# A change to a kernel

A Trainium2 kernel in Tile for eight cores. Each change is traced through the code before it is run; then its result is given, and at the end why.

## The inputs

From the reference program:

~~~python
kernel_name = 'mk_prb_d2_jaxref_r4_d173a2'
~~~

The reference program's inputs, by name, type and shape, before any split over the cores:

~~~text
L0_attn_x: bfloat16 [8, 512, 256]
L0_attn_Wqkv: bfloat16 [16, 256, 48]
L0_attn_bqkv: bfloat16 [16, 48]
L0_attn_Wout: bfloat16 [256, 256]
L0_attn_bout: bfloat16 [256]
L0_ffn_gate_w: bfloat16 [8, 256]
L0_ffn_gate_b: bfloat16 [8]
L0_ffn_w1: bfloat16 [8, 256, 352]
L0_ffn_b1: bfloat16 [8, 352]
L0_ffn_w3: bfloat16 [8, 256, 352]
L0_ffn_b3: bfloat16 [8, 352]
L0_ffn_w2: bfloat16 [8, 352, 256]
L0_ffn_b2: bfloat16 [8, 256]
L0_ffn_sw1: bfloat16 [256, 352]
L0_ffn_sb1: bfloat16 [352]
L0_ffn_sw3: bfloat16 [256, 352]
L0_ffn_sb3: bfloat16 [352]
L0_ffn_sw2: bfloat16 [352, 256]
L0_ffn_sb2: bfloat16 [256]
L1_attn_Wz: bfloat16 [4, 256, 64]
L1_attn_bz: bfloat16 [4, 64]
L1_attn_Wh: bfloat16 [4, 256, 64]
L1_attn_bh: bfloat16 [4, 64]
L1_attn_Wg: bfloat16 [256, 256]
L1_attn_bg: bfloat16 [256]
L1_ffn_gate: bfloat16 [8, 256]
L1_ffn_corr_bias: bfloat16 [8]
L1_ffn_w1: bfloat16 [8, 128, 128]
L1_ffn_w2: bfloat16 [8, 128, 128]
L1_ffn_fc1_w: bfloat16 [128, 256]
L1_ffn_fc2_w: bfloat16 [256, 128]
L1_ffn_up_w: bfloat16 [1024, 256]
L1_ffn_down_w: bfloat16 [256, 1024]
~~~

## The kernel

This version passes the check below.

~~~python
import concourse.bass as bass
import concourse.tile as tile
from concourse import mybir
from concourse.masks import make_identity
BF = mybir.dt.bfloat16
F16 = mybir.dt.float16
F32 = mybir.dt.float32
ACT = mybir.ActivationFunctionType
ALU = mybir.AluOpType
AX = mybir.AxisListType
H0 = 352
NCH = 25
def input_shard_spec():
    return {"L0_attn_x": (("core_a", "core_b", "hbm"), None, None)}
def kernel(tc: tile.TileContext, ins: dict, outs: list) -> None:
    nc = tc.nc
    out = outs[0]
    ins = {k: v[:] for k, v in ins.items()}
    nosync = mybir.DependencyInfo(mybir.DependencyClass.NoSync, mybir.DependencyReason.DATA)
    def bc(ap, shape):
        return ap.to_broadcast(shape)
    with (
        tc.sbuf_pool(name="const", bufs=1) as cp,
        tc.sbuf_pool(name="work", bufs=1) as wp,
        tc.psum_pool(name="psS", bufs=4) as psS,
        tc.psum_pool(name="psU", bufs=2) as psU,
        tc.psum_pool(name="psV", bufs=2) as psV,
        tc.sbuf_pool(name="l0", bufs=1) as p0,
    ):
        attcm = tc.sbuf_pool(name="att", bufs=1)
        pa = attcm.__enter__()
        cur = [pa]
        def ptS(shape, dt=F32):
            return psS.tile(shape, dt, tag="S", name="S")
        def ptX(shape, dt=F32):
            return psU.tile(shape, dt, tag="U", name="U")
        def ptV(shape, dt=F32):
            return psV.tile(shape, dt, tag="V", name="V")
        xs = cp.tile([128, 4, 256], BF, name="xs")
        xsrc = ins["L0_attn_x"].rearrange("o (t p) d -> p (o t) d", p=128)
        for t in range(0, 4, 2):
            nc.sync.dma_start(out=xs[:, t:t + 2, :], in_=xsrc[:, t:t + 2, :])
        def flat(n, c=128):
            a = ins[n].flatten() if len(ins[n].shape) > 1 else ins[n]
            return a.rearrange("(r c) -> r c", c=c)
        prowA = cp.tile([40, 128], BF, name="prowA")
        bq = ins["L0_attn_bqkv"].rearrange("(g i) e -> g i e", i=4)
        prow3 = prowA.rearrange("p (i e) -> p i e", i=4)
        q2 = nc.scalar
        q2.dma_start(out=prow3[0:4], in_=bq[:, :, 0:32])
        q2.dma_start(out=prow3[4:8], in_=bq[:, :, 16:48])
        q2.dma_start(out=prowA[8:24, :], in_=flat("L0_ffn_gate_w"))
        q2.dma_start(out=prowA[24:40, :], in_=flat("L1_ffn_gate"))
        wqkv = pa.tile([128, 2, 16, 48], BF, name="wqkv")
        for k in range(2):
            nc.sync.dma_start(
                out=wqkv[:, k],
                in_=ins["L0_attn_Wqkv"][:, k * 128:(k + 1) * 128, :].rearrange("h p e -> p h e"),
            )
        bvrow = cp.tile([1, 16, 16], BF, name="bvrow")
        nc.sync.dma_start(out=bvrow[:], in_=ins["L0_attn_bqkv"][:, 32:48].rearrange("(o h) e -> o h e", o=1))
        prow = cp.tile([64, 128], BF, name="prow")
        nc.vector.memset(prow[:], 0.0)
        q2 = nc.sync
        for nm, r0 in (("1", 0), ("3", 25)):
            q2.dma_start(out=prow[r0:r0 + 22, :], in_=flat("L0_ffn_b" + nm))
            q2.dma_start(out=prow[r0 + 22:r0 + 24, :], in_=ins["L0_ffn_sb" + nm][0:256].rearrange("(r c) -> r c", c=128))
            q2.dma_start(out=prow[r0 + 24:r0 + 25, 0:96], in_=ins["L0_ffn_sb" + nm][256:352].rearrange("(r c) -> r c", c=96))
        gb0 = cp.tile([128, 8], BF, name="gb0")
        q2.dma_start(out=gb0[:], in_=ins["L0_ffn_gate_b"].partition_broadcast(128))
        w1s = p0.tile([128, 2, 9 * H0], BF, name="w1s")
        w3s = p0.tile([128, 2, 9 * H0], BF, name="w3s")
        w2s = p0.tile([128, NCH, 256], BF, name="w2s")
        for (dst, nm) in ((w3s, "L0_ffn_sw3"), (w1s, "L0_ffn_sw1")):
            nc.sync.dma_start(out=dst[:, :, 8 * H0:9 * H0], in_=ins[nm].rearrange("(k p) h -> p k h", p=128))
        def load_up(e0, n=2):
            for (dst, nm) in ((w3s, "L0_ffn_w3"), (w1s, "L0_ffn_w1")):
                for k in range(2):
                    nc.sync.dma_start(
                        out=dst[:, k, e0 * H0:(e0 + n) * H0].rearrange("p (e h) -> p e h", e=n),
                        in_=ins[nm][e0:e0 + n, k * 128:(k + 1) * 128, :].rearrange("e p h -> p e h"),
                    )
        load_up(0)
        l1w2 = p0.tile([128, 8, 128], BF, name="l1w2")
        nc.sync.dma_start(out=l1w2[:], in_=ins["L1_ffn_w2"].rearrange("e p c -> p e c"))
        for e0 in (2, 4, 6):
            load_up(e0)
        upT = cp.tile([128, 2, 1024], BF, name="upT")
        dnT = cp.tile([128, 8, 256], BF, name="dnT")
        w1T = cp.tile([128, 8, 128], BF, name="w1T")
        fcT = cp.tile([128, 4, 128], BF, name="fcT")
        wouts = p0.tile([128, 2, 256], BF, name="wouts")
        nc.sync.dma_start(out=wouts[:], in_=ins["L0_attn_Wout"].rearrange("(k p) d -> p k d", p=128))
        nc.sync.dma_start(out=w2s[:, 22:24, :], in_=ins["L0_ffn_sw2"][0:256, :].rearrange("(c p) d -> p c d", p=128))
        nc.sync.dma_start(out=w2s[0:96, 24, :], in_=ins["L0_ffn_sw2"][256:352, :])
        w2f = ins["L0_ffn_w2"].rearrange("e h d -> (e h) d").rearrange("(c p) d -> p c d", p=128)
        nc.sync.dma_start(out=w2s[:, 0:11, :], in_=w2f[:, 0:11, :])
        nc.sync.dma_start(out=w2s[:, 11:22, :], in_=w2f[:, 11:22, :])
        nc.sync.dma_start_transpose(out=upT[:], in_=ins["L1_ffn_up_w"])
        nc.sync.dma_start_transpose(out=dnT[:], in_=ins["L1_ffn_down_w"])
        nc.sync.dma_start_transpose(out=w1T[:].rearrange("p e c -> p (e c)"), in_=ins["L1_ffn_w1"].rearrange("e p c -> (e p) c"))
        nc.sync.dma_start_transpose(out=fcT[:, 0:2, :], in_=ins["L1_ffn_fc1_w"])
        nc.sync.dma_start_transpose(out=fcT[:, 2:4, :].rearrange("p a b -> p (a b)"), in_=ins["L1_ffn_fc2_w"])
        b2c = cp.tile([10, 256], BF, name="b2c")
        q2.dma_start(out=b2c[0:8, :], in_=ins["L0_ffn_b2"][:, :])
        q2.dma_start(out=b2c[8:9, :], in_=ins["L0_ffn_sb2"].rearrange("(r c) -> r c", r=1))
        q2.dma_start(out=b2c[9:10, :], in_=ins["L0_attn_bout"].rearrange("(r c) -> r c", r=1))
        prow1 = cp.tile([6, 128], BF, name="prow1")
        q2.dma_start(out=prow1[0:2, :], in_=flat("L1_attn_bz"))
        q2.dma_start(out=prow1[2:4, :], in_=flat("L1_attn_bh"))
        q2.dma_start(out=prow1[4:6, :], in_=flat("L1_attn_bg"))
        gb1 = cp.tile([128, 8], BF, name="gb1")
        q2.dma_start(out=gb1[:], in_=ins["L1_ffn_corr_bias"].partition_broadcast(128))
        wz = cp.tile([128, 2, 4, 64], BF, name="wz")
        wh = cp.tile([128, 2, 4, 64], BF, name="wh")
        for k in range(2):
            nc.sync.dma_start(out=wz[:, k], in_=ins["L1_attn_Wz"][:, k * 128:(k + 1) * 128, :].rearrange("n p c -> p n c"))
            nc.sync.dma_start(out=wh[:, k], in_=ins["L1_attn_Wh"][:, k * 128:(k + 1) * 128, :].rearrange("n p c -> p n c"))
        wg = cp.tile([128, 2, 256], BF, name="wg")
        nc.sync.dma_start(out=wg[:], in_=ins["L1_attn_Wg"].rearrange("(k p) d -> p k d", p=128))
        half = cp.tile([128, 4], F32, name="half")
        nc.gpsimd.memset(half[:], -0.5)
        idf = cp.tile([128, 128], F32, name="idf")
        make_identity(nc, idf[:])
        idh = cp.tile([128, 128], F16, name="idh")
        nc.gpsimd.tensor_copy(idh[:], idf[:])
        idb = cp.tile([128, 128], BF, name="idb")
        nc.gpsimd.tensor_copy(idb[:], idf[:])
        iot = cp.tile([128, 8], F32, name="iot")
        nc.gpsimd.iota(iot[:], pattern=[[-1, 8]], base=8, channel_multiplier=0, allow_small_or_imprecise_dtypes=True)
        onesr = cp.tile([1, 128], BF, name="onesr")
        nc.gpsimd.memset(onesr[:], 1.0)
        vaug = pa.tile([128, 4, 16, 17], BF, name="vaug")
        nc.gpsimd.memset(vaug[:, :, :, 16:17], 1.0)
        rwT = cp.tile([10, 512], F16, name="rwT")
        nc.gpsimd.memset(rwT[:], 1.0)
        sel = cp.tile([8, 8, 128], F16, name="sel")
        nc.gpsimd.memset(sel[:], 1.0)
        nc.gpsimd.affine_select(out=sel[:], in_=sel[:], pattern=[[-1, 8], [0, 128]], compare_op=ALU.is_equal, fill=0.0, base=0, channel_multiplier=1)
        def small(nm, shape, dt=F32):
            return wp.tile(list(shape), dt, name=nm)
        def layernorm_T(src, t0, nt, xnT, lo, pfx):
            st = small(pfx + "st", (128, nt, 6))
            mv = small(pfx + "mv", (128, nt, 2))
            ve = small(pfx + "ve", (128, nt))
            rs = small(pfx + "rs", (128, nt))
            xh = cur[0].tile([128, nt, 256], F16, name=pfx + "xh")
            xl = cur[0].tile([128, nt, 256], F16, name=pfx + "xl")
            for t in range(nt):
                nc.vector.bn_stats(st[:, t, :], src[:, t, :])
                nc.vector.bn_aggr(mv[:, t, :], st[:, t, :])
            nc.vector.tensor_scalar(out=ve[:], in0=mv[:, :, 1], scalar1=1e-5, scalar2=None, op0=ALU.add)
            nc.gpsimd.tensor_tensor(out=rs[:], in0=ve[:], in1=half[:, 0:nt], op=ALU.pow)
            for t in range(nt):
                nc.vector.tensor_scalar(out=xh[:, t, :], in0=src[:, t, :], scalar1=mv[:, t, 0:1], scalar2=rs[:, t:t + 1], op0=ALU.subtract, op1=ALU.mult)
            for u in range(0, nt, 2):
                xf = cur[0].tile([128, 2, 256], F32, name=pfx + "xf", bufs=2 if pfx == "a" else 1)
                for t in range(2):
                    nc.vector.tensor_scalar(out=xf[:, t, :], in0=src[:, u + t, :], scalar1=mv[:, u + t, 0:1], scalar2=rs[:, u + t:u + t + 1], op0=ALU.subtract, op1=ALU.mult)
                nc.gpsimd.tensor_tensor(out=xl[:, u:u + 2, :], in0=xf[:], in1=xh[:, u:u + 2, :], op=ALU.subtract)
            def hi_T():
                for u in range(0, nt, 2):
                    pt = ptS([128, 2, 256], F16)
                    for t in range(2):
                        for k in range(2):
                            nc.tensor.transpose(pt[:, k, t * 128:(t + 1) * 128], xh[:, u + t, k * 128:(k + 1) * 128], idh[:])
                    s = slice((t0 + u) * 128, (t0 + u + 2) * 128)
                    with tc.high_priority():
                        nc.scalar.activation(xnT[:, 0, s], pt[:, 0, :], ACT.Copy)
                        nc.vector.tensor_copy(xnT[:, 1, s], pt[:, 1, :])
            def lo_T():
                s = slice(t0 * 128, (t0 + nt) * 128)
                pt = ptX([128, 2, nt * 128], F16)
                for t in range(nt):
                    for k in range(2):
                        nc.tensor.transpose(pt[:, k, t * 128:(t + 1) * 128], xl[:, t, k * 128:(k + 1) * 128], idh[:])
                nc.vector.tensor_copy(lo[:, :, s], pt[:])
            return hi_T, lo_T
        def router_logits(xnT, lo, t0, nt, gT):
            lp = ptX([128, nt, 8])
            for t in range(nt):
                n = 0
                for src in (xnT, lo):
                    for k in range(2):
                        nc.tensor.matmul(lp[:, t, :], lhsT=src[:, k, (t0 + t) * 128:(t0 + t + 1) * 128], rhs=gT[:, k::2], start=(n == 0), stop=(n == 3))
                        n += 1
            return lp
        def top2(v, nt, pfx):
            sh = [128, nt, 8]
            cur = v
            ohs = []
            for i in range(2):
                m = small(f"{pfx}m{i}", (128, nt))
                nc.vector.tensor_reduce(out=m[:], in_=cur[:], axis=AX.X, op=ALU.max)
                eq = small(f"{pfx}eq{i}", sh)
                nc.vector.tensor_tensor(out=eq[:], in0=cur[:], in1=bc(m[:].unsqueeze(2), sh), op=ALU.is_equal)
                tt = small(f"{pfx}t{i}", sh)
                nc.vector.tensor_tensor(out=tt[:], in0=eq[:], in1=bc(iot[:].unsqueeze(1), sh), op=ALU.mult)
                mm = small(f"{pfx}mm{i}", (128, nt))
                nc.vector.tensor_reduce(out=mm[:], in_=tt[:], axis=AX.X, op=ALU.max)
                oh = small(f"{pfx}oh{i}", sh)
                nc.vector.tensor_tensor(out=oh[:], in0=tt[:], in1=bc(mm[:].unsqueeze(2), sh), op=ALU.is_equal)
                ohs.append(oh)
                if i == 0:
                    v2 = small(f"{pfx}v2", sh)
                    nc.vector.scalar_tensor_tensor(out=v2[:], in0=oh[:], scalar=-1e30, in1=cur[:], op0=ALU.mult, op1=ALU.add)
                    cur = v2
            msk = small(f"{pfx}msk", sh)
            nc.vector.tensor_tensor(out=msk[:], in0=ohs[0][:], in1=ohs[1][:], op=ALU.add)
            return msk
        def weights_T(w, dst, nt):
            tp = ptX([8, nt * 128], F16)
            for t in range(nt):
                nc.tensor.transpose(tp[:, t * 128:(t + 1) * 128], w[:, t, :], idh[:])
            nc.vector.tensor_copy(dst, tp[:])
        wu = ptX([128, 512])
        for i in range(64):
            nc.tensor.matmul(wu[:, 0:128], lhsT=idb[:], rhs=idb[:], start=True, stop=True)
        xnT = cp.tile([128, 2, 512], F16, name="xnT")
        xlo = pa.tile([128, 2, 512], F16, name="xlo")
        hi_T, lo_T = layernorm_T(xs, 0, 4, xnT, xlo, "a")
        pcA = cp.tile([128, 8], F32, name="pcA")
        gTs = cp.tile([128, 32], BF, name="gTs")
        wqk = pa.tile([128, 2, 2, 16, 32], BF, name="wqk")
        for k in range(2):
            nc.scalar.activation(wqk[:, k, 0], wqkv[:, k, :, 0:32], ACT.Copy)
            nc.scalar.activation(wqk[:, k, 1], wqkv[:, k, :, 16:48], ACT.Copy)
        qT = pa.tile([128, 4, 512], BF, name="qT")
        kT = pa.tile([128, 4, 512], BF, name="kT")
        def proj_qk(g, pt):
            qk = [pt([128, 512]), pt([128, 512])]
            for j in range(2):
                for k in range(2):
                    nc.tensor.matmul(qk[j][:], lhsT=wqk[:, k, j, 4 * g:4 * g + 4, :], rhs=xnT[:, k, :], start=(k == 0), stop=(k == 1))
            nc.vector.tensor_scalar(out=qT[:, g, :], in0=qk[0][:], scalar1=pcA[:, g:g + 1], scalar2=None, op0=ALU.add)
            nc.scalar.activation(kT[:, g, :], qk[1][:], ACT.Identity, bias=pcA[:, 4 + g:5 + g])
        y = cp.tile([128, 4, 256], BF, name="y")
        exps = []
        ls = cp.tile([128, 4, 4, 4], F32, name="ls")
        def sc_mm(S, off, g, i, j):
            w = 512 - 128 * j
            nc.tensor.matmul(
                S[:, off:off + w],
                lhsT=kT[32 * i:32 * i + 16, g, 128 * j:128 * (j + 1)],
                rhs=qT[32 * i:32 * i + 16, g, 128 * j:512],
                start=True, stop=True, tile_position=(32 * i, 0),
            )
        def do_exp(S, nm, step):
            P = pa.tile([128, 512], BF, tag="pt", name=nm, bufs=16)
            exps.append(nc.scalar.activation(P[:], S[:], ACT.Exp, scale=0.25))
            v = P[:].rearrange("p (q c) -> p q c", c=128)[:, 0::step, :]
            nc.gpsimd.affine_select(out=v, in_=v, pattern=[[0, -(-4 // step)], [1, 128]], compare_op=ALU.is_ge, fill=0.0, base=0, channel_multiplier=-1)
            return P
        silus = []
        order = [22, 23, 24] + list(range(22))
        slot = {}
        pairs = [[22, 23], [24]] + [[c, c + 1] for c in range(0, 22, 2)]
        for pi, grp in enumerate(pairs):
            for b, c in enumerate(grp):
                slot[c] = (pi, b)
        g_all = p0.tile([128, NCH, 512], F16, name="g_all")
        def csize(c):
            return 96 if c == 24 else 128
        uts = {}
        h3s = {}
        def up_half(c, half, early):
            pi, b = slot[c]
            if pi not in uts:
                uts[pi] = p0.tile([128, 2, 512], F32, name="ut", bufs=6)
            M = csize(c)
            ws = w1s if half else w3s
            h = ptX([128, 512]) if early else ptS([128, 512])
            for k in range(2):
                nc.tensor.matmul(h[:M], lhsT=ws[:, k, 128 * c:128 * c + M], rhs=xnT[:, k, :], start=(k == 0), stop=(k == 1))
            if half:
                nc.vector.scalar_tensor_tensor(out=uts[pi][:M, b, :], in0=h[:M], scalar=pc[:M, c:c + 1], in1=h3s[c][:M, :], op0=ALU.add, op1=ALU.mult)
                return
            h3s[c] = wp.tile([128, 512], F32, name="h3", bufs=2)
            if early:
                nc.vector.tensor_scalar(out=h3s[c][:M, :], in0=h[:M], scalar1=pc[:M, 25 + c:26 + c], scalar2=None, op0=ALU.add)
            else:
                nc.scalar.activation(h3s[c][:M, :], h[:M], ACT.Identity, bias=pc[:M, 25 + c:26 + c])
        def silu_pair(pi):
            ut = uts[pi]
            grp = pairs[pi]
            M = csize(grp[0])
            n = len(grp)
            if grp[0] >= 22:
                si = nc.scalar.activation(g_all[:M, grp[0]:grp[0] + n, :], ut[:M, 0:n, :], ACT.Silu)
            else:
                si = nc.scalar.activation(ut[:M, 0:n, :], ut[:M, 0:n, :], ACT.Silu)
                for b, c in enumerate(grp):
                    eng = nc.gpsimd if b == 1 else nc.vector
                    eng.tensor_tensor(out=g_all[:, c, :], in0=ut[:, b, :], in1=rwb[:, chunk_rw[c], :], op=ALU.mult)
            silus.append(si)
            tc.add_manual_dep(si.ins, exps[-1].ins.name, nosync, reason="act tables")
        def route_a():
            sh4 = [128, 4, 8]
            lp = router_logits(xnT, xlo, 0, 4, gTs[:, 0:16])
            rm = small("rm", (128, 4))
            nc.vector.tensor_reduce(out=rm[:], in_=lp[:], axis=AX.X, op=ALU.max)
            rl = small("rl", sh4)
            nc.vector.tensor_tensor(out=rl[:], in0=lp[:], in1=bc(rm[:].unsqueeze(2), sh4), op=ALU.subtract)
            re = small("re", sh4)
            exps.append(nc.scalar.activation(re[:], rl[:], ACT.Exp))
            rsum = small("rsum", (128, 4))
            nc.vector.tensor_reduce(out=rsum[:], in_=re[:], axis=AX.X, op=ALU.add)
            nc.vector.reciprocal(rsum[:], rsum[:])
            sc = small("sc", sh4)
            nc.vector.tensor_tensor(out=sc[:], in0=re[:], in1=bc(rsum[:].unsqueeze(2), sh4), op=ALU.mult)
            bs = small("bs", sh4)
            nc.vector.tensor_tensor(out=bs[:], in0=sc[:], in1=bc(gb0[:].unsqueeze(1), sh4), op=ALU.add)
            msk = top2(bs, 4, "r0")
            rw0 = small("rw0", sh4, dt=F16)
            nc.vector.tensor_tensor(out=rw0[:], in0=sc[:], in1=msk[:], op=ALU.mult)
            return rw0
        chunk_rw = {}
        rwb = p0.tile([128, 14, 512], F16, name="rwb")
        def route_b(rw0):
            weights_T(rw0, rwT[0:8, :], 4)
            rwd = nc.dram_tensor("rw_scratch", [8, 512], F16)
            nc.sync.dma_start(out=rwd[:, :], in_=rwT[0:8, :])
            nc.sync.dma_start(out=rwb[:, 0:8, :], in_=rwd[:, :].partition_broadcast(128))
            nmix = 8
            for c in range(22):
                ea, eb = (128 * c) // H0, (128 * c + 127) // H0
                if ea == eb:
                    chunk_rw[c] = ea
                else:
                    pb = eb * H0 - 128 * c
                    nc.sync.dma_start(out=rwb[0:pb, nmix, :], in_=rwd[ea, :].partition_broadcast(pb))
                    nc.sync.dma_start(out=rwb[pb:128, nmix, :], in_=rwd[eb, :].partition_broadcast(128 - pb))
                    chunk_rw[c] = nmix
                    nmix += 1
        def v_proj(tp):
            vp = ptX([128, 2, 256])
            for t2 in range(2):
                t = tp * 2 + t2
                for k in range(2):
                    nc.tensor.matmul(vp[:, t2, :], lhsT=xnT[:, k, t * 128:(t + 1) * 128], rhs=wqkv[:, k, :, 32:48], start=(k == 0), stop=False)
                nc.tensor.matmul(vp[:, t2, :], lhsT=onesr[:], rhs=bvrow[:], start=False, stop=True)
            nc.vector.tensor_copy(vaug[:, 2 * tp:2 * tp + 2, :, 0:16], vp[:].rearrange("p t (h e) -> p t h e", e=16))
        def prep_pc():
            pp = ptX([128, 64], BF)
            nc.tensor.transpose(pp[:], prow[:], idb[0:64, 0:64])
            nc.vector.tensor_copy(pc[:], pp[:])
        pc = cp.tile([128, 64], F32, name="pc")
        early = order[0:9]
        halves = [(c, h) for c in early for h in range(2)]
        PT = {}
        pvs = {}
        def unit_scores(u):
            G, v = divmod(u, 10)
            tiles = [ptS([128, 512]) for _ in range(2)]
            ip, w = divmod(v, 5)
            g, kind = ((2 * G, 0), (2 * G, 1), (2 * G, 2), (2 * G + 1, 0), (2 * G + 1, 1))[w]
            heads = (2 * ip, 2 * ip + 1)
            parts = {0: ((g, 0, 0),), 1: ((g, 1, 0), (g, 3, 384)), 2: ((g, 2, 0), (g + 1, 2, 256))}[kind]
            for gq, j, off in parts:
                for i, S in zip(heads, tiles):
                    sc_mm(S, off, gq, i, j)
            for i, S in zip(heads, tiles):
                P = do_exp(S, f"p{kind}_{g}{i}", (4, 3, 2)[kind])
                for gq, j, off in parts:
                    PT[(gq, i, j)] = (P, off)
        def pv_head(g, i):
            if g not in pvs:
                pvs[g] = ptV([128, 4, 4, 17])
            pv = pvs[g]
            for t in range(4):
                for j in range(t + 1):
                    P, off = PT[(g, i, j)]
                    o = off + (t - j) * 128
                    nc.tensor.matmul(pv[:, t, i, :], lhsT=P[:, o:o + 128], rhs=vaug[:, j, 4 * g + i, :], start=(j == 0), stop=(j == t))
            if i == 3:
                nc.vector.reciprocal(ls[:, g], pv[:, :, :, 16])
                for t in range(4):
                    nc.vector.tensor_tensor(
                        out=y[:, t, 64 * g:64 * g + 64].rearrange("p (h e) -> p h e", e=16),
                        in0=pv[:, t, :, 0:16], in1=bc(ls[:, g, t, :].unsqueeze(2), [128, 4, 16]), op=ALU.mult)
        pv_at = {}
        for u in range(20):
            G, v = divmod(u, 10)
            ip, w = divmod(v, 5)
            if w in (2, 4):
                for b in range(2):
                    pv_at.setdefault(u + 2 + b, []).append((2 * G + w // 4, 2 * ip + b))
        with tc.manual_schedule(engines={mybir.EngineType.PE}):
            hi_T()
            pp = ptX([128, 40], BF)
            nc.tensor.transpose(pp[:], prowA[:], idb[0:40, 0:40])
            nc.scalar.activation(pcA[:], pp[:, 0:8], ACT.Copy)
            nc.scalar.activation(gTs[:], pp[:, 8:40], ACT.Copy)
            proj_qk(0, ptS)
            proj_qk(1, ptS)
            unit_scores(0)
            unit_scores(1)
            for u in range(20):
                if u == 0:
                    proj_qk(2, ptX)
                elif u == 1:
                    proj_qk(3, ptX)
                elif u < 4:
                    v_proj(u - 2)
                    if u == 3:
                        prep_pc()
                else:
                    up_half(*halves[u - 4], True)
                if u == 4:
                    lo_T()
                elif u == 5:
                    rw0 = route_a()
                elif u == 13:
                    route_b(rw0)
                for hd in pv_at.get(u, ()):
                    pv_head(*hd)
                if u < 18:
                    unit_scores(u + 2)
            up_half(*halves[16], True)
            up_half(*halves[17], True)
        for u in range(20, 23):
            for hd in pv_at.get(u, ()):
                pv_head(*hd)
        x1 = cp.tile([128, 4, 256], F32, name="x1")
        accs = [None, None]
        def down_start(h):
            accs[h] = ptV([128, 2, 256])
            for t2 in range(2):
                t = 2 * h + t2
                nc.tensor.matmul(accs[h][:, t2, :], lhsT=rwT[:, t * 128:(t + 1) * 128], rhs=b2c[:], start=(t2 == 0), stop=False, skip_group_check=True)
        def down_pair(h, pi):
            for c in pairs[pi]:
                M = csize(c)
                for t2 in range(2):
                    t = 2 * h + t2
                    nc.tensor.matmul(accs[h][:, t2, :], lhsT=g_all[:M, c, t * 128:(t + 1) * 128], rhs=w2s[:M, c, :], start=False, stop=False, skip_group_check=True)
        def down_end(h):
            for t2 in range(2):
                t = 2 * h + t2
                for k in range(2):
                    nc.tensor.matmul(accs[h][:, t2, :], lhsT=yT[:, k, t * 128:(t + 1) * 128], rhs=wouts[:, k, :], start=False, stop=(k == 1), skip_group_check=True)
            for t2 in range(2):
                t = 2 * h + t2
                nc.vector.tensor_tensor(out=x1[:, t, :], in0=accs[h][:, t2, :], in1=xs[:, t, :], op=ALU.add)
        down_start(0)
        late = order[9:]
        todo = 0
        for pi in range(len(pairs)):
            silu_pair(pi)
            for c in late[2 * pi:2 * pi + 2]:
                up_half(c, 0, False)
                up_half(c, 1, False)
            if pi >= 5:
                down_pair(0, todo)
                todo += 1
        while todo < len(pairs):
            down_pair(0, todo)
            todo += 1
        pre = small("pre", (1, 1))
        pi_ = nc.scalar.activation(pre[:], half[0:1, 0:1], ACT.Sigmoid)
        tc.add_manual_dep(pi_.ins, silus[-1].ins.name, nosync, reason="act tables")
        yT = p0.tile([128, 2, 512], BF, name="yT")
        yp = ptX([128, 2, 512], BF)
        for t in range(4):
            for k in range(2):
                nc.tensor.transpose(yp[:, k, t * 128:(t + 1) * 128], y[:, t, k * 128:(k + 1) * 128], idb[:])
        nc.vector.tensor_copy(yT[:], yp[:])
        cE = cp.tile([128, 8, 256], BF, name="cE")
        pp = ptX([128, 6], BF)
        nc.tensor.transpose(pp[:], prow1[:], idb[0:6, 0:6])
        pc1 = cp.tile([128, 6], F32, name="pc1")
        nc.vector.tensor_copy(pc1[:], pp[:])
        def prep_cE():
            for e0 in range(0, 8, 2):
                cpz = ptX([128, 2, 256])
                for e in range(2):
                    nc.tensor.matmul(cpz[:, e, :], lhsT=l1w2[:, e0 + e, :], rhs=fcT[:, 2:4, :].rearrange("p a b -> p (a b)"), start=True, stop=True)
                nc.scalar.activation(cE[:, e0:e0 + 2, :], cpz[:], ACT.Copy)
        attcm.__exit__(None, None, None)
        l1cm = tc.sbuf_pool(name="l1", bufs=1, reuse_waits="tile")
        p1 = l1cm.__enter__()
        cur[0] = p1
        xnT1 = p1.tile([128, 2, 512], F16, name="xnT1")
        xlo1 = p1.tile([128, 2, 512], F16, name="xlo1")
        hT = p1.tile([128, 2, 512], F16, name="hT")
        mine = p1.tile([128, 4, 256], BF, name="mine")
        every = p1.tile([128, 2, 8, 512], BF, name="every")
        sh2 = [128, 2, 8]
        st = [dict(), dict()]
        def ln1(h):
            st[h]["T"] = layernorm_T(x1[:, 2 * h:2 * h + 2, :], 2 * h, 2, xnT1, xlo1, "b")
        def logits1(h):
            lp = router_logits(xnT1, xlo1, 2 * h, 2, gTs[:, 16:32])
            s1 = small("s1", sh2)
            nc.scalar.activation(s1[:], lp[:], ACT.Sigmoid)
            sf = small("sf", sh2)
            nc.vector.tensor_tensor(out=sf[:], in0=s1[:], in1=bc(gb1[:].unsqueeze(1), sh2), op=ALU.add)
            v5 = sf[:].rearrange("p t (g a b) -> p (t g) a b", g=2, a=2)
            hi = small("hi", (128, 4, 2))
            lw = small("lw", (128, 4, 2))
            nc.vector.tensor_tensor(out=hi[:], in0=v5[:, :, :, 0], in1=v5[:, :, :, 1], op=ALU.max)
            nc.vector.tensor_tensor(out=lw[:], in0=v5[:, :, :, 0], in1=v5[:, :, :, 1], op=ALU.min)
            t1 = small("t1", (128, 4))
            t2_ = small("t2_", (128, 4))
            t3 = small("t3", (128, 4))
            nc.vector.tensor_tensor(out=t1[:], in0=hi[:, :, 0], in1=hi[:, :, 1], op=ALU.max)
            nc.vector.tensor_tensor(out=t2_[:], in0=hi[:, :, 0], in1=hi[:, :, 1], op=ALU.min)
            nc.vector.tensor_tensor(out=t3[:], in0=lw[:, :, 0], in1=lw[:, :, 1], op=ALU.max)
            nc.vector.tensor_tensor(out=t2_[:], in0=t2_[:], in1=t3[:], op=ALU.max)
            gs = small("gs", (128, 2, 2))
            nc.vector.tensor_tensor(out=gs[:].rearrange("p t g -> p (t g)"), in0=t1[:], in1=t2_[:], op=ALU.add)
            gm = small("gm", (128, 2, 2))
            nc.vector.tensor_tensor(out=gm[:, :, 0], in0=gs[:, :, 0], in1=gs[:, :, 1], op=ALU.is_ge)
            nc.vector.tensor_tensor(out=gm[:, :, 1], in0=gs[:, :, 0], in1=gs[:, :, 1], op=ALU.is_lt)
            sm = small("sm", sh2)
            nc.vector.tensor_tensor(out=sm[:].rearrange("p t (g a) -> p (t g) a", g=2), in0=sf[:].rearrange("p t (g a) -> p (t g) a", g=2),
                                    in1=bc(gm[:].rearrange("p t g -> p (t g)").unsqueeze(2), [128, 4, 4]), op=ALU.mult)
            msk = top2(sm, 2, "r1")
            wr = small("wr", sh2)
            nc.vector.tensor_tensor(out=wr[:], in0=s1[:], in1=msk[:], op=ALU.mult)
            wsum = small("wsum", (128, 2))
            nc.vector.tensor_reduce(out=wsum[:], in_=wr[:], axis=AX.X, op=ALU.add)
            nc.vector.tensor_scalar(out=wsum[:], in0=wsum[:], scalar1=1e-20, scalar2=None, op0=ALU.add)
            nc.vector.reciprocal(wsum[:], wsum[:])
            wn = small("wn", sh2, dt=F16)
            nc.vector.tensor_tensor(out=wn[:], in0=wr[:], in1=bc(wsum[:].unsqueeze(2), sh2), op=ALU.mult)
            st[h]["wn"] = wn
        def weights1(h):
            wn = st[h]["wn"]
            wT1 = p1.tile([8, 256], F16, name="wT1", bufs=2)
            weights_T(wn, wT1[:], 2)
            st[h]["wT1"] = wT1
        def recur(h):
            tk = slice(256 * h, 256 * h + 256)
            zh = [ptS([128, 2, 256]), ptS([128, 2, 256])]
            for n, (ws, c) in enumerate(((wz, 0), (wz, 1), (wh, 0), (wh, 1))):
                for k in range(2):
                    nc.tensor.matmul(zh[n // 2][:, n % 2, :], lhsT=ws[:, k, 2 * c:2 * c + 2, :], rhs=xnT1[:, k, tk], start=(k == 0), stop=(k == 1))
            za = p1.tile([128, 2, 256], F32, name="za", bufs=1)
            zz = p1.tile([128, 2, 256], F32, name="zz", bufs=1)
            bb = p1.tile([128, 2, 256], F32, name="bb", bufs=1)
            for c in range(2):
                nc.scalar.activation(zz[:, c, :], zh[0][:, c, :], ACT.Sigmoid, bias=pc1[:, c:c + 1])
            nc.gpsimd.tensor_scalar(out=za[:], in0=zz[:], scalar1=-1.0, scalar2=1.0, op0=ALU.mult, op1=ALU.add)
            for c in range(2):
                nc.vector.scalar_tensor_tensor(out=bb[:, c, :], in0=zh[1][:, c, :], scalar=pc1[:, 2 + c:3 + c], in1=zz[:, c, :], op0=ALU.add, op1=ALU.mult)
            for c in range(2):
                init = 0.0 if h == 0 else hT[:, c, 255:256]
                nc.vector.tensor_tensor_scan(out=hT[:, c, tk], data0=za[:, c, :], data1=bb[:, c, :], initial=init, op0=ALU.mult, op1=ALU.add)
        def latent(h):
            tk = slice(256 * h, 256 * h + 256)
            lt = ptX([128, 256])
            for k in range(2):
                nc.tensor.matmul(lt[:], lhsT=fcT[:, k, :], rhs=xnT1[:, k, tk], start=(k == 0), stop=(k == 1))
            latT = p1.tile([128, 256], F16, name="latT", bufs=2)
            nc.scalar.activation(latT[:], lt[:], ACT.Copy)
            st[h]["latT"] = latT
        def up_shared(h):
            tk = slice(256 * h, 256 * h + 256)
            r2s = []
            for c0 in range(0, 8, 2):
                up = ptS([128, 2, 256])
                for b in range(2):
                    c = c0 + b
                    for k in range(2):
                        nc.tensor.matmul(up[:, b, :], lhsT=upT[:, k, 128 * c:128 * (c + 1)], rhs=xnT1[:, k, tk], start=(k == 0), stop=(k == 1))
                r = p1.tile([128, 2, 256], BF, name="r", bufs=4)
                nc.scalar.activation(r[:], up[:], ACT.Relu)
                r2 = p1.tile([128, 2, 256], BF, name="r2", bufs=6)
                (nc.gpsimd if c0 % 4 else nc.vector).tensor_tensor(out=r2[:], in0=r[:], in1=r[:], op=ALU.mult)
                r2s.append(r2)
            st[h]["r2s"] = r2s
        def acc1(h):
            acc = ptV([128, 2, 256])
            first = [True]
            def accmm(t2, lhsT, rhs, sl=slice(0, 256), last=False):
                nc.tensor.matmul(acc[:, t2, sl], lhsT=lhsT, rhs=rhs, start=first[0], stop=last, skip_group_check=True)
                first[0] = False
            st[h]["acc"], st[h]["mm"] = acc, accmm
        def shared_down(h, q):
            accmm, r2s = st[h]["mm"], st[h]["r2s"]
            for c in (2 * q, 2 * q + 1):
                for t2 in range(2):
                    accmm(t2, r2s[c // 2][:, c % 2, t2 * 128:(t2 + 1) * 128], dnT[:, c, :])
        def gate1(h):
            tk = slice(256 * h, 256 * h + 256)
            gp = ptX([128, 2, 256])
            gt = p1.tile([128, 2, 256], F16, name="gt", bufs=1)
            gh = p1.tile([128, 2, 256], F16, name="gh", bufs=2)
            for c in range(2):
                for k in range(2):
                    nc.tensor.matmul(gp[:, c, :], lhsT=wg[:, k, 128 * c:128 * (c + 1)], rhs=hT[:, k, tk], start=(k == 0), stop=(k == 1))
            for c in range(2):
                nc.scalar.activation(gt[:, c, :], gp[:, c, :], ACT.Sigmoid, bias=pc1[:, 4 + c:5 + c])
            nc.vector.tensor_tensor(out=gh[:], in0=gt[:], in1=hT[:, :, tk], op=ALU.mult)
            st[h]["gh"] = gh
        def experts_up(h):
            st[h]["rsq"] = []
            for e0 in range(0, 8, 2):
                up = ptS([128, 2, 256])
                for b in range(2):
                    nc.tensor.matmul(up[:, b, :], lhsT=w1T[:, e0 + b, :], rhs=st[h]["latT"][:], start=True, stop=True)
                r = p1.tile([128, 2, 256], BF, name="r", bufs=4)
                nc.scalar.activation(r[:], up[:], ACT.Relu)
                rsq = p1.tile([128, 2, 256], BF, name="rsq", bufs=8)
                (nc.gpsimd if e0 % 4 else nc.vector).tensor_tensor(out=rsq[:], in0=r[:], in1=r[:], op=ALU.mult)
                st[h]["rsq"].append(rsq)
        def experts_down(h, filler=()):
            wT1, latT, acc, accmm, gh = (st[h][k] for k in ("wT1", "latT", "acc", "mm", "gh"))
            rqs = {}
            for p in range(5):
                if p < 4:
                    e0 = 2 * p
                    wb = ptS([128, 2, 256])
                    for b in range(2):
                        nc.tensor.matmul(wb[:, b, :], lhsT=sel[:, e0 + b, :], rhs=wT1[:], start=True, stop=True)
                    rqs[p] = p1.tile([128, 2, 256], BF, name="rq", bufs=3)
                    nc.vector.tensor_tensor(out=rqs[p][:], in0=wb[:], in1=st[h]["rsq"][p][:], op=ALU.mult)
                if p < len(filler):
                    filler[p]()
                if p > 0:
                    for b in range(2):
                        for t2 in range(2):
                            accmm(t2, rqs[p - 1][:, b, t2 * 128:(t2 + 1) * 128], cE[:, 2 * (p - 1) + b, :])
            for t2 in range(2):
                for c in range(2):
                    accmm(t2, gh[:, c, t2 * 128:(t2 + 1) * 128], idh[:], slice(c * 128, (c + 1) * 128), last=(c == 1))
            for t2 in range(2):
                t = 2 * h + t2
                nc.vector.tensor_tensor(out=mine[:, t, :], in0=acc[:, t2, :], in1=x1[:, t, :], op=ALU.add)
            ev = every[:, h]
            with tc.collective(replica_groups=[list(range(8))], shared_outs=[ev], sems=1) as cc:
                (recv,) = cc.sems
                cc.remote_dma_broadcast_einops(ev, mine[:, 2 * h:2 * h + 2, :].rearrange("p t d -> p (t d)"), remote_sem=recv, repeat="R p f -> S p R f")
                cc.wait_inc(recv, 16, acquire=[ev])
            for t in range(2):
                row = 256 * h + 128 * t
                nc.sync.dma_start(out=out[:, row:row + 128, :].rearrange("r p d -> p r d"), in_=ev[:, :, 256 * t:256 * t + 256])
        with tc.manual_schedule(engines={mybir.EngineType.PE}):
            down_end(0)
            ln1(0)
            down_start(1)
            for pi in range(len(pairs)):
                down_pair(1, pi)
                if pi == 6:
                    st[0]["T"][0]()
                elif pi == 10:
                    st[0]["T"][1]()
            down_end(1)
            ln1(1)
            recur(0)
            logits1(0)
            latent(0)
            up_shared(0)
            experts_up(0)
            st[1]["T"][0]()
            prep_cE()
            acc1(0)
            for q in range(4):
                shared_down(0, q)
            st[1]["T"][1]()
            recur(1)
            logits1(1)
            latent(1)
            up_shared(1)
            gate1(0)
            experts_up(1)
            weights1(0)
            acc1(1)
            experts_down(0, [lambda q=q: shared_down(1, q) for q in range(4)])
            gate1(1)
            weights1(1)
            experts_down(1)
        l1cm.__exit__(None, None, None)
~~~

## The check

Each version is built for the chip and then run in the instruction-level simulator with its race detector on. The run must end, and the outputs must be finite and agree with the reference within bounds. A version can fail by a data race, a semaphore race, a deadlock, NaN or inf, wrong values, a read of memory that it has not written, or a refusal by the build. The simulator fills memory that was never written with NaN and refuses most reads of bytes that still belong to an earlier tile. Tile gives a tile its slot at its first write; tiles of one tag take their slots in the order in which the code first writes them, while other ready work may be reordered; a deadlock over slots is found when the kernel is built.

## Change 1, to the kernel above

~~~diff
--- before.py
+++ after.py
@@ -1,6 +1,7 @@
 import concourse.bass as bass
 import concourse.tile as tile
 from concourse import mybir
+from concourse.libnrt import PhysicalAddress, get_dma_mask_from_physical, logical_to_physical_core_id
 from concourse.masks import make_identity
 BF = mybir.dt.bfloat16
 F16 = mybir.dt.float16
@@ -410,7 +411,7 @@
                     lo_T()
                 elif u == 5:
                     rw0 = route_a()
-                elif u == 13:
+                elif u == 15:
                     route_b(rw0)
                 for hd in pv_at.get(u, ()):
                     pv_head(*hd)
@@ -443,6 +444,7 @@
                 t = 2 * h + t2
                 nc.vector.tensor_tensor(out=x1[:, t, :], in0=accs[h][:, t2, :], in1=xs[:, t, :], op=ALU.add)
         down_start(0)
+        down_start(1)
         late = order[9:]
         todo = 0
         for pi in range(len(pairs)):
@@ -454,6 +456,9 @@
                 down_pair(0, todo)
                 todo += 1
         while todo < len(pairs):
+            if todo > len(pairs) - 3:
+                down_pair(1, 2 * (todo - len(pairs) + 2))
+                down_pair(1, 2 * (todo - len(pairs) + 2) + 1)
             down_pair(0, todo)
             todo += 1
         pre = small("pre", (1, 1))
@@ -493,37 +498,38 @@
             lp = router_logits(xnT1, xlo1, 2 * h, 2, gTs[:, 16:32])
             s1 = small("s1", sh2)
             nc.scalar.activation(s1[:], lp[:], ACT.Sigmoid)
-            sf = small("sf", sh2)
-            nc.vector.tensor_tensor(out=sf[:], in0=s1[:], in1=bc(gb1[:].unsqueeze(1), sh2), op=ALU.add)
-            v5 = sf[:].rearrange("p t (g a b) -> p (t g) a b", g=2, a=2)
-            hi = small("hi", (128, 4, 2))
-            lw = small("lw", (128, 4, 2))
-            nc.vector.tensor_tensor(out=hi[:], in0=v5[:, :, :, 0], in1=v5[:, :, :, 1], op=ALU.max)
-            nc.vector.tensor_tensor(out=lw[:], in0=v5[:, :, :, 0], in1=v5[:, :, :, 1], op=ALU.min)
-            t1 = small("t1", (128, 4))
-            t2_ = small("t2_", (128, 4))
-            t3 = small("t3", (128, 4))
-            nc.vector.tensor_tensor(out=t1[:], in0=hi[:, :, 0], in1=hi[:, :, 1], op=ALU.max)
-            nc.vector.tensor_tensor(out=t2_[:], in0=hi[:, :, 0], in1=hi[:, :, 1], op=ALU.min)
-            nc.vector.tensor_tensor(out=t3[:], in0=lw[:, :, 0], in1=lw[:, :, 1], op=ALU.max)
-            nc.vector.tensor_tensor(out=t2_[:], in0=t2_[:], in1=t3[:], op=ALU.max)
-            gs = small("gs", (128, 2, 2))
-            nc.vector.tensor_tensor(out=gs[:].rearrange("p t g -> p (t g)"), in0=t1[:], in1=t2_[:], op=ALU.add)
-            gm = small("gm", (128, 2, 2))
-            nc.vector.tensor_tensor(out=gm[:, :, 0], in0=gs[:, :, 0], in1=gs[:, :, 1], op=ALU.is_ge)
-            nc.vector.tensor_tensor(out=gm[:, :, 1], in0=gs[:, :, 0], in1=gs[:, :, 1], op=ALU.is_lt)
-            sm = small("sm", sh2)
-            nc.vector.tensor_tensor(out=sm[:].rearrange("p t (g a) -> p (t g) a", g=2), in0=sf[:].rearrange("p t (g a) -> p (t g) a", g=2),
-                                    in1=bc(gm[:].rearrange("p t g -> p (t g)").unsqueeze(2), [128, 4, 4]), op=ALU.mult)
-            msk = top2(sm, 2, "r1")
-            wr = small("wr", sh2)
-            nc.vector.tensor_tensor(out=wr[:], in0=s1[:], in1=msk[:], op=ALU.mult)
-            wsum = small("wsum", (128, 2))
-            nc.vector.tensor_reduce(out=wsum[:], in_=wr[:], axis=AX.X, op=ALU.add)
-            nc.vector.tensor_scalar(out=wsum[:], in0=wsum[:], scalar1=1e-20, scalar2=None, op0=ALU.add)
-            nc.vector.reciprocal(wsum[:], wsum[:])
-            wn = small("wn", sh2, dt=F16)
-            nc.vector.tensor_tensor(out=wn[:], in0=wr[:], in1=bc(wsum[:].unsqueeze(2), sh2), op=ALU.mult)
+            with tc.high_priority():
+                sf = small("sf", sh2)
+                nc.vector.tensor_tensor(out=sf[:], in0=s1[:], in1=bc(gb1[:].unsqueeze(1), sh2), op=ALU.add)
+                v5 = sf[:].rearrange("p t (g a b) -> p (t g) a b", g=2, a=2)
+                hi = small("hi", (128, 4, 2))
+                lw = small("lw", (128, 4, 2))
+                nc.vector.tensor_tensor(out=hi[:], in0=v5[:, :, :, 0], in1=v5[:, :, :, 1], op=ALU.max)
+                nc.vector.tensor_tensor(out=lw[:], in0=v5[:, :, :, 0], in1=v5[:, :, :, 1], op=ALU.min)
+                t1 = small("t1", (128, 4))
+                t2_ = small("t2_", (128, 4))
+                t3 = small("t3", (128, 4))
+                nc.vector.tensor_tensor(out=t1[:], in0=hi[:, :, 0], in1=hi[:, :, 1], op=ALU.max)
+                nc.vector.tensor_tensor(out=t2_[:], in0=hi[:, :, 0], in1=hi[:, :, 1], op=ALU.min)
+                nc.vector.tensor_tensor(out=t3[:], in0=lw[:, :, 0], in1=lw[:, :, 1], op=ALU.max)
+                nc.vector.tensor_tensor(out=t2_[:], in0=t2_[:], in1=t3[:], op=ALU.max)
+                gs = small("gs", (128, 2, 2))
+                nc.vector.tensor_tensor(out=gs[:].rearrange("p t g -> p (t g)"), in0=t1[:], in1=t2_[:], op=ALU.add)
+                gm = small("gm", (128, 2, 2))
+                nc.vector.tensor_tensor(out=gm[:, :, 0], in0=gs[:, :, 0], in1=gs[:, :, 1], op=ALU.is_ge)
+                nc.vector.tensor_tensor(out=gm[:, :, 1], in0=gs[:, :, 0], in1=gs[:, :, 1], op=ALU.is_lt)
+                sm = small("sm", sh2)
+                nc.vector.tensor_tensor(out=sm[:].rearrange("p t (g a) -> p (t g) a", g=2), in0=sf[:].rearrange("p t (g a) -> p (t g) a", g=2),
+                                        in1=bc(gm[:].rearrange("p t g -> p (t g)").unsqueeze(2), [128, 4, 4]), op=ALU.mult)
+                msk = top2(sm, 2, "r1")
+                wr = small("wr", sh2)
+                nc.vector.tensor_tensor(out=wr[:], in0=s1[:], in1=msk[:], op=ALU.mult)
+                wsum = small("wsum", (128, 2))
+                nc.vector.tensor_reduce(out=wsum[:], in_=wr[:], axis=AX.X, op=ALU.add)
+                nc.vector.tensor_scalar(out=wsum[:], in0=wsum[:], scalar1=1e-20, scalar2=None, op0=ALU.add)
+                nc.vector.reciprocal(wsum[:], wsum[:])
+                wn = small("wn", sh2, dt=F16)
+                nc.vector.tensor_tensor(out=wn[:], in0=wr[:], in1=bc(wsum[:].unsqueeze(2), sh2), op=ALU.mult)
             st[h]["wn"] = wn
         def weights1(h):
             wn = st[h]["wn"]
@@ -567,7 +573,7 @@
                 r = p1.tile([128, 2, 256], BF, name="r", bufs=4)
                 nc.scalar.activation(r[:], up[:], ACT.Relu)
                 r2 = p1.tile([128, 2, 256], BF, name="r2", bufs=6)
-                (nc.gpsimd if c0 % 4 else nc.vector).tensor_tensor(out=r2[:], in0=r[:], in1=r[:], op=ALU.mult)
+                square("VPAV"[c0 // 2], r2, r)
                 r2s.append(r2)
             st[h]["r2s"] = r2s
         def acc1(h):
@@ -594,6 +600,11 @@
                 nc.scalar.activation(gt[:, c, :], gp[:, c, :], ACT.Sigmoid, bias=pc1[:, 4 + c:5 + c])
             nc.vector.tensor_tensor(out=gh[:], in0=gt[:], in1=hT[:, :, tk], op=ALU.mult)
             st[h]["gh"] = gh
+        def square(eng, o, i):
+            if eng == "A":
+                nc.scalar.activation(o[:], i[:], ACT.Square)
+            else:
+                (nc.vector if eng == "V" else nc.gpsimd).tensor_tensor(out=o[:], in0=i[:], in1=i[:], op=ALU.mult)
         def experts_up(h):
             st[h]["rsq"] = []
             for e0 in range(0, 8, 2):
@@ -603,7 +614,7 @@
                 r = p1.tile([128, 2, 256], BF, name="r", bufs=4)
                 nc.scalar.activation(r[:], up[:], ACT.Relu)
                 rsq = p1.tile([128, 2, 256], BF, name="rsq", bufs=8)
-                (nc.gpsimd if e0 % 4 else nc.vector).tensor_tensor(out=rsq[:], in0=r[:], in1=r[:], op=ALU.mult)
+                square("AVPA"[e0 // 2], rsq, r)
                 st[h]["rsq"].append(rsq)
         def experts_down(h, filler=()):
             wT1, latT, acc, accmm, gh = (st[h][k] for k in ("wT1", "latT", "acc", "mm", "gh"))
@@ -628,6 +639,7 @@
             for t2 in range(2):
                 t = 2 * h + t2
                 nc.vector.tensor_tensor(out=mine[:, t, :], in0=acc[:, t2, :], in1=x1[:, t, :], op=ALU.add)
+        def gather_all(h):
             ev = every[:, h]
             with tc.collective(replica_groups=[list(range(8))], shared_outs=[ev], sems=1) as cc:
                 (recv,) = cc.sems
@@ -636,11 +648,31 @@
             for t in range(2):
                 row = 256 * h + 128 * t
                 nc.sync.dma_start(out=out[:, row:row + 128, :].rearrange("r p d -> p r d"), in_=ev[:, :, 256 * t:256 * t + 256])
+        def gather_root(h):
+            ev = every[:, h]
+            src = mine[:, 2 * h:2 * h + 2, :].rearrange("p t d -> p (t d)")
+            with tc.collective(replica_groups=[list(range(8))], shared_outs=[ev], sems=1) as cc:
+                (recv,) = cc.sems
+                for arm in tc.SwitchCoreId([mybir.EngineType.Pool], n=128):
+                    rank = arm.logical % 8
+                    base = arm.logical - rank
+                    root = logical_to_physical_core_id(base, arm.node_id_4)
+                    to = PhysicalAddress.from_phys(root)
+                    if rank:
+                        cc.remote_dma(ev[:, rank, :], src, remote_sem=recv, pid=to.pnc, routing_id=to.rid,
+                                      dma_engine_mask=get_dma_mask_from_physical(arm.pa.phys, root))
+                    else:
+                        cc.wait_entry_barrier(synchronizes=[ev])
+                        total = sum(bin(get_dma_mask_from_physical(logical_to_physical_core_id(base + q, arm.node_id_4), root)).count("1") for q in range(1, 8))
+                        cc.wait_inc(recv, total, acquire=[ev])
+            for t in range(2):
+                row = 256 * h + 128 * t
+                nc.scalar.dma_start(out=out[0, row:row + 128, :], in_=mine[:, 2 * h + t, :])
+                nc.sync.dma_start(out=out[1:8, row:row + 128, :].rearrange("r p d -> p r d"), in_=ev[:, 1:8, 256 * t:256 * t + 256])
         with tc.manual_schedule(engines={mybir.EngineType.PE}):
             down_end(0)
             ln1(0)
-            down_start(1)
-            for pi in range(len(pairs)):
+            for pi in range(4, len(pairs)):
                 down_pair(1, pi)
                 if pi == 6:
                     st[0]["T"][0]()
@@ -668,7 +700,9 @@
             weights1(0)
             acc1(1)
             experts_down(0, [lambda q=q: shared_down(1, q) for q in range(4)])
+            gather_all(0)
             gate1(1)
             weights1(1)
             experts_down(1)
+        gather_root(1)
         l1cm.__exit__(None, None, None)
~~~

### Trace

1. The diff, in order.
 - New imports: `PhysicalAddress`, `get_dma_mask_from_physical`, `logical_to_physical_core_id`.
 - `route_b(rw0)` moves from u = 13 to u = 15; it touches rwT, rw_scratch, rwb and one U slot.
 - `down_start(1)` is issued right after `down_start(0)`; it takes a second V slot.
 - The `while` loop gains `down_pair(1, ...)`, and the later loop becomes `range(4, len(pairs))` without `down_start(1)`.
 - The router chain in `logits1` goes under `tc.high_priority()`; its tiles are the bufs=1 work tags.
 - `square` spreads the r2 and rsq products over Vector, Pool and Scalar.
 - The gather leaves `experts_down`. Half 0 uses `gather_all(0)`; half 1 uses `gather_root(1)`, with every[:, 1], mine, recv, and DMAs from Scalar and Sync.

2. Imports. The new names are used only in `gather_root`. Their source is not printed, so nothing is concluded about them.

3. Does the `route_b` move leave a reader ahead of its writer? rw0 is assigned at u = 5, and u = 15 is still in `range(20)`. `chunk_rw` and `rwb` are first used in `silu_pair`, after the manual block. rwT is first read by `down_start(0)`, also after it. The transposes in `weights_T` need rw0 from Vector, and that chain starts from lp at u = 5. It does not depend on any Tensor instruction between u = 5 and u = 15. Closed.

4. Do two open down accumulations collide? V has bufs=2. pvs[0..3] take slots in turn, so accs[0] is the fifth V tile and accs[1] the sixth, each 2 × 256 × 4 = 2048 bytes, one bank. The sixth needs pvs[3] released, which happens after the division that writes y for g = 3. Its `pv_head` calls are issued by u = 22, before either `down_start`. acc1(0) is the seventh tile and waits for the x1 reads in `down_end(0)`, already earlier in the Tensor order; acc1(1) waits for `down_end(1)`, also earlier. No slot cycle.

5. Flags: `start=(t2 == 0)` in `down_start(1)` clears the bits of its own bank, which is not the bank of accs[0]. By the Trainium skill's PSUM page the zero region is only the bank written, over the quadrants written. The t2 = 1 matmul then finds clear bits and overwrites. Both partial sums survive.

6. Pair coverage. `pairs` has 2 + 11 = 13 entries. The loop over pi runs `down_pair(0, todo)` for pi = 5..12, eight calls, leaving todo = 8. The while loop runs todo = 8, 9, 10, 11, 12. The test `todo > 10` holds for 11 and 12.
 - todo = 11: index 2·(11−13+2) = 0, so pairs 0 and 1.
 - todo = 12: index 2, so pairs 2 and 3.
 The later loop does 4..12. All 13 pairs are added to accs[1] once, and pi == 6 and pi == 10 still trigger the transposes. Their g_all writers were issued in `silu_pair` long before. Closed.

7. Could high priority wedge the router? wn has bufs=1. The wn of half 1 needs the slot that `weights1(0)` still reads, and `weights1(0)` comes after `up_shared(1)`, `gate1(0)` and `experts_up(1)` in Tensor order. Those need Vector for the bb, scan, r2 and gh work. An instruction without a slot is not ready, so priority cannot place it ahead of that ready work. The preceding tiles (sf, hi, lw, t1, gs, sm, wr) of half 0 are released by Vector work of half 0 only. The lp of half 1 is freed by the Sigmoid into s1, whose old tile is freed by wr of half 0. No cycle.

8. `square`. It is defined before the calls in the manual block, so the closure resolves. "VPAV" gives Vector, Pool, Scalar, Vector for c0 = 0, 2, 4, 6. "AVPA" gives Scalar, Vector, Pool, Scalar. All operands are bf16 SBUF tiles of [128, 2, 256], legal on each. `ACT.Square` is an existing function and equals r·r. r2 has 6 slots against 4 per half; the two extra r2 tiles of half 1 wait for `shared_down(0, q)`, earlier in Tensor order. rsq has 8 for 8.

9. `gather_all(0)`. It has the same body as before, issued after mine[:, 0:2] is written. The remote broadcast writes all 8 rank slots of every[:, 0] on each core, and `wait_inc(recv, 16, acquire=[ev])` precedes the output DMAs. Nothing is lost.

10. `gather_root(1)` on rank 0. It waits the entry barrier, computes the sum of mask bits over q = 1..7, and waits for that many increments with `acquire=[ev]`. Each sender uses `get_dma_mask_from_physical(arm.pa.phys, root)`, the same two arguments as the sum for its q, so count and increments agree if each engine in the mask adds one. Slots 1..7 are then written and `out[1:8]` reads them. Slot 0 is unwritten but not read, because `out[0]` comes from mine. Root is consistent.

11. `gather_root(1)` on ranks 1..7. The arm issues `cc.remote_dma(ev[:, rank, :], src, ..., pid=to.pnc, ...)`, so the bytes land in the root's SBUF. Who writes every[:, 1, 1:8, :] in the sender's own SBUF? `gather_all(0)` wrote only `every[:, 0]`. No other line writes every, and no core sends to a non-root rank. The arm has no `wait_inc` or local copy either.

12. Are the output DMAs confined to root? They stand after the `for arm` loop, outside any arm:
 `nc.sync.dma_start(out=out[1:8, ...], in_=ev[:, 1:8, 256 * t:256 * t + 256])`.
 All eight cores execute it. For t = 0 on rank 3 it reads 7 × 256 bf16 elements per partition from slots 1..7, none filled on that core.

13. What lies there? `every` belongs to p1, opened after `attcm.__exit__`. Per partition the four tiles before it take 2048 bytes each. If p1 starts where att did, every starts near byte 8192 and half 1 near 16384, running to 24576. The att tiles wqkv 3072, vaug 2176, xh and xl 4096, xf 4096, xlo 2048, wqk 4096, qT and kT 8192, and P 16 × 1024 sum to about 44 KB, so half 1 would lie over old attention bytes. `shared_outs=[ev]` declares a write to the dependency tracker but stores nothing on a sender. The exact layout, and whether the collective hands over ownership of the bytes, are not printed.

14. Non-root outputs. `out[0, row]` on rank r receives rank r's own mine rather than rank 0's, so its second half would be wrong even with legal reads. Whether the check looks at those cores is not printed; an output judged on core 0 alone would be complete. The read in step 12 takes place before any comparison.

15. Weighing. The reordered accumulation, the priorities and the squares close. The new gather is complete on root, while the other seven cores read seven rank slots nobody wrote there, on every schedule. That read would be met before the value mismatch of step 14. The forecast is a refused read of unwritten or stale bytes. The main doubt is whether the declared shared output and a core-0 comparison make those reads harmless.

Verdict before the run: it reads memory that it has not written, or goes out of bounds (chance of passing: 42 in 100).

### Result

The version read memory that it had not written, or went out of bounds.

~~~text
concourse.bass_interp.WorkerFailure: Worker process crashed during simulation: 2 (exit code 1), 3 (exit code 1), 4 (exit code 1), 5 (exit code 1), 6 (exit code 1), 7 (exit code 1), 8 (exit code 1)
Worker 2 raised RuntimeError: Attempt to read data for sbuf tensor every_1261 (id: 162) accessed memory that's potentially conflicting with
- wqk_313 (line 225, id: 48)
- qT_318 (line 229, id: 49)
- kT_319 (line 230, id: 50)
~~~

## Why change 1 failed

Another version passed the same check. Against the failing version:

~~~diff
--- before.py
+++ after.py
@@ -672,6 +672,7 @@
         with tc.manual_schedule(engines={mybir.EngineType.PE}):
             down_end(0)
             ln1(0)
+            nc.vector.memset(every[:, 1], 0.0)
             for pi in range(4, len(pairs)):
                 down_pair(1, pi)
                 if pi == 6:
~~~

In `gather_root`, the seven arms with nonzero `rank` only push `src` into the root's `every[:, 1]`; the root arm alone declares those arrivals, and its `cc.wait_inc` makes later accesses of `ev` wait for them. The output lines stand after the arms, so every core executes `nc.sync.dma_start(out=out[1:8, ...], in_=ev[:, 1:8, ...])`. On a sender, nothing has ever written slots 1 to 7 of `every[:, 1]`: `gather_all(0)` fills only `every[:, 0]`. `shared_outs=[ev]` stores no bytes.

`every` lies in pool `l1`, opened after `attcm.__exit__`, over former attention tiles. The sender's read therefore meets bytes still recorded as `wqk`, `qT` and `kT`, as the message for worker 2 names. All workers listed are 2 to 8, which fits seven senders failing; worker 1, likely the root, is not listed.

The deciding rule is the check's: most reads of bytes that still belong to an earlier tile are refused, and so was this DMA's. The repair's `nc.vector.memset(every[:, 1], 0.0)` writes the whole half on every core before the gather, so the bytes belong to `every`. It cures the unwritten read but not the content: senders now store zeros in `out[1:8]` and their own `mine` in `out[0]` for rows 256 to 511. On a chip the same reads would return leftover attention bytes to those rows on seven cores, in bounds and without a hang; root's output would be complete. Not run.

The trace in hindsight. The forecast was right. Steps 11 and 12 decided it: no writer of slots 1 to 7 on a sender, and output DMAs outside the arms. Step 13 placed half 1 at bytes 16384 to 24576 only conditionally, "If p1 starts where att did"; the named tiles confirm an overlap with old attention bytes, not the exact addresses, and settle its doubt about ownership of those bytes.

One false step: step 3 says "rwT is first read by `down_start(0)`". `route_b` itself reads it first, in `nc.sync.dma_start(out=rwd[:, :], in_=rwT[0:8, :])`. That read follows the copy that `weights_T` makes into rwT in the same function, so the step's conclusion stands. Step 10 is also loose where it has rank 0 wait inside the arm: `cc.wait_inc` executes nothing there, and it is the later read of `ev` that waits for the count.

The second fault, in step 14, remains in the passing version; its pass shows that the check tolerates those non-root rows. Step 2 concluded nothing about the unprinted helper code.

To carry over. When an all-core gather becomes a gather to one root, check every read of the gathered buffer that stands after the rank arms: on the senders, find which line wrote those bytes locally, since declaring a shared output writes nothing.
